# A change to a kernel

A Trainium2 kernel in raw Bass. Each change is traced through the code before it is run; then its result is given, and at the end why.

## The inputs

From the reference program:

~~~python
kernel_name = 'mk_xattn_ffn_d2_seqx_r8_758b27'
~~~

The reference program's inputs, by name, type and shape:

~~~text
x: float32 [32, 64, 512]
ctx_4096: float32 [32, 64, 512]
L0_ffn_lora_A: float32 [8, 16, 512]
L0_ffn_lora_B: float32 [8, 512, 16]
L0_ffn_W: float32 [512, 512]
L0_ffn_bias: float32 [512]
L0_ffn_lora_weights: float32 [8]
L1_xattn_Wq: float32 [512, 512]
L1_xattn_bq: float32 [512]
L1_xattn_Wk: float32 [512, 128]
L1_xattn_bk: float32 [128]
L1_xattn_Wv: float32 [512, 128]
L1_xattn_bv: float32 [128]
L1_xattn_Wo: float32 [512, 512]
L1_xattn_bo: float32 [512]
L1_ffn_gate_w: float32 [512, 8]
L1_ffn_up_w: float32 [512, 1024]
L1_ffn_down_w: float32 [1024, 512]
L1_ffn_fc1_w: float32 [512, 256]
L1_ffn_fc2_w: float32 [256, 512]
L1_ffn_expert_w: float32 [256, 256]
L1_ffn_ln_gamma: float32 [512]
L1_ffn_ln_beta: float32 [512]
~~~

## The kernel

This version passes the check below. Parts that the changes do not touch are left out, as marked.

~~~python
from contextlib import ExitStack
import concourse.bass as bass
import numpy as np
from concourse import mybir
ALU = mybir.AluOpType
ACT = mybir.ActivationFunctionType
AX = mybir.AxisListType
F32 = mybir.dt.float32
F32R = mybir.dt.float32r
BF16 = mybir.dt.bfloat16
P = 128
BATCHES, SEQ, D = 32, 64, 512
TOKENS = BATCHES * SEQ
NT = TOKENS // P
DC = D // P
TOP = 8
# ... lines 17 to 19 left out
KVW = NKV * HD
PAIRS = NKV // 2
# ... lines 22 to 27 stand in the diff
HEAD0, PAIR0, ONES0, HALF0 = IDENT0 + P, IDENT0 + 136, IDENT0 + 138, IDENT0 + 170
EPS0, MINUS0, SEL0 = HALF0 + 1, HALF0 + 2, HALF0 + 3
# ... lines 30 to 32 left out
def transform(n, inputs, swapped):
    h = n // 2
    m = np.zeros((inputs, n))
    s = np.arange(inputs)
# ... lines 37 to 55 left out
def constants():
# ... lines 57 to 59 left out
    for b in range(2):
        rows = slice(SEQ * b, SEQ * b + SEQ)
        plain = transform(SEQ, SEQ, False)
        dft[rows, Q0:Q0 + P] = np.concatenate([plain, plain], axis=1)
        dft[rows, K0:K0 + P] = np.concatenate([plain, transform(SEQ, SEQ, True)], axis=1)
        dft[rows, V0:V0 + P] = ends(transform(2 * SEQ, 2 * SEQ - 1, False))
        dft[rows, W0:W0 + P] = transform(2 * SEQ, SEQ, False)
        small[rows, ICORR0:ICORR0 + SEQ] = inverse(SEQ, SEQ, b, 1)
# ... lines 68 to 76 left out
    small[:, HALF0], small[:, EPS0], small[:, MINUS0] = -0.5, EPS, -1.0
    return dft.astype(np.float32), small.astype(np.float32)
# ... lines 79 to 88 stand in the diff
        def sb(name, shape, dt=F32, stack=ctx):
            return stack.enter_context(nc.sbuf_tensor(name, shape, dt))
# ... lines 91 to 93 left out
        ps_b = ctx.enter_context(nc.psum_tensor("ps_b", [P, 1024], F32))
        singles = [ctx.enter_context(nc.psum_tensor(f"bank{i}", [P, 512], F32)) for i in (4, 5)]
        wide = ctx.enter_context(nc.psum_tensor("wide", [P, 1024], F32))
        bank = [ps_a[:, 0:512], ps_a[:, 512:1024], ps_b[:, 0:512], ps_b[:, 512:1024],
                singles[0][:], singles[1][:], wide[:, 0:512], wide[:, 512:1024]]
        small = sb("small", [P, SEL0 - FIRST])
        ident = small[:, IDENT0 - FIRST:IDENT0 - FIRST + P]
# ... lines 101 to 107 left out
        gamma_all = sb("gamma_all", [P, D])
        beta_all = sb("beta_all", [P, D])
# ... lines 110 to 117 stand in the diff
            b_raw = sb("b_raw", [P, D], stack=tmp)
            b_t = sb("b_t", [P, D], stack=tmp)
# ... lines 120 to 123 left out
            gate_raw = sb("gate_raw", [P, DC, EXPERTS], stack=tmp)
# ... lines 125 to 129 left out
        xn3, ctx2, ct_h, ct_l, xt_h, xt_l = x_in, ctx_t, c_h, c_l, x_h, x_l
# ... lines 131 to 175 left out
        y_flat = y[:].rearrange("p g b q -> p (g b q)")
# ... lines 177 to 183 stand in the diff
        bn4, mv4, va4, rs4 = (sb(n, [P, w]) for n, w in (("bn4", 6), ("mv4", 2), ("va4", 1), ("rs4", 1)))
        bn5, mv5, va5, rs5 = (sb(n, [P, w]) for n, w in (("bn5", 6), ("mv5", 2), ("va5", 1), ("rs5", 1)))
# ... lines 186 to 195 stand in the diff
            stage_hi stage_lo
            nm1_s nb1_s nm2_s nb2_s x_loaded ctx_loaded res_loaded bn1_s mv1_s va1_s rs1_s xn1_s
            q_ps qf_s k_ps prod_s v_ps vf_s vsw_s corr_ps tops_s shift_s exp_s rep_s sum_s inv_s sub_s wgt_s
            wt_ps wt_s wf_ps prod2_s o_ps x1_s bn2_s mv2_s va2_s rs2_s xn2_s
            xt_ps xt_s ffn_ps x2_raw x2_res x2_s x2_stored x2_odd_stored""".split()
        S = {name: sem(name) for name in SEMS}
        x2_stored = (S["x2_stored"], S["x2_odd_stored"])
        block = ctx.enter_context(nc.Block())
        def cols(w, c, n):
            return w[:, c * n:(c + 1) * n]
        def rows(dram, t):
            return dram[bass.ts(t, P), :]
        LEAD = 3
        def pass1_loop(body, peeled=lambda i: None):
            for i in range(-LEAD, NT + 2):
                body(i)
                peeled(i)
        def live(t):
            return not isinstance(t, int) or 0 <= t < NT
        LEAD2 = 4
# ... lines 216 to 226 stand in the diff
                peeled(i)
            with eng.Fori(2, NT - LEAD2) as i:
                body(i)
            for i in range(NT - LEAD2, NT + 1):
                body(i)
        wo_v = wo.rearrange("(h g d) n -> h d g n", h=NKV, g=GROUPS)
# ... lines 233 to 238 left out
        WEIGHTS = {
            -2: ([(stage3, wq.rearrange("(c p) n -> p c n", p=P))], wq_h[:], wq_l[:]),
            -1: ([(stage3[HD * h:HD * (h + 1)], wo_v[h]) for h in range(NKV)], wo_h[:], wo_l[:]),
            0: ([(stage_kv[:, :, 0:KVW], wk.rearrange("(c p) n -> p c n", p=P)),
                 (stage_kv[:, :, KVW:2 * KVW], wv.rearrange("(c p) n -> p c n", p=P))], wkv_h[:], wkv_l[:]),
# ... lines 244 to 248 left out
        def staged_before(i):
            return isinstance(i, int) and i - 1 in WEIGHTS
        @block.sync
        def _(sp):
            sp.dma_start(small[:], small_in[:, FIRST:SEL0]).then_inc(S["const_in"], 16)
            sp.dma_start(x_in[:], rows(x_rows, 0)).then_inc(S["x_loaded"], 16)
            sp.dma_start(dft[:], dft_in).then_inc(S["dft_loaded"], 16)
            sp.dma_start(ctx_t[:], rows(ctx_rows, 0)).then_inc(S["ctx_loaded"], 16)
            sp.dma_start(first[:], small_in[:, 0:FIRST]).then_inc(S["first_in"], 16)
            sp.dma_start(a_raw[:], lora_a).then_inc(S["lora_in"], 16)
            sp.dma_start(b_raw[:], lora_bt).then_inc(S["lora_in"], 16)
            sp.dma_start(coef[:], lora_w).then_inc(S["lora_in"], 16)
            sp.dma_start(w0_sum[:], w0_t.rearrange("(c p) o -> p c o", p=P)).then_inc(S["lora_in"], 16)
            def load2(t):
                if live(t):
                    if isinstance(t, int) and t < 2:
                        sp.wait_ge(x2_stored[t], 16)
                        sp.wait_ge(S["xn1_s"], NT)
# ... lines 267 to 274 stand in the diff
                t = i + 1
                if live(t):
                    wait(sp, S["x1_s"], t)
                    sp.dma_start(x_res[:], rows(x_rows, t)).then_inc(S["res_loaded"], 16)
                t = i + 3
                if live(t) and t > 0:
                    sp.wait_ge(S["v_ps"], t)
                    sp.dma_start(ctx_t[:], rows(ctx_rows, t)).then_inc(S["ctx_loaded"], 16)
                if early(i, 1):
                    load2(1)
                t = i + 4
                if live(t):
                    sp.wait_ge(S["xn1_s"], t)
                    sp.dma_start(x_in[:], rows(x_rows, t)).then_inc(S["x_loaded"], 16)
# ... lines 289 to 293 left out
                if live(t):
                    sp.wait_ge(S["x2_s"], t + 1)
                    sp.dma_start(rows(x2_rows, t), x2s[t % 2][:]).then_inc(x2_stored[t % 2], 16)
            def peeled(i):
                if i == -3:
# ... lines 299 to 301 left out
                    sp.dma_start(gate_raw[:], gate_w.rearrange("(c p) n -> p c n", p=P)).then_inc(S["merge_in"], 16)
# ... lines 303 to 308 left out
            def body2(i):
# ... lines 310 to 312 left out
                if live(t):
                    wait(sp, S["x3_s"], t)
                    if isinstance(t, int) and t == 0:
                        sp.wait_ge(S["sel_s"], 3)
                    sp.dma_start(x2_res[:], rows(x2_rows, t)).then_inc(S["res2_loaded"], 16)
                t = i - 1
                if live(t):
                    sp.wait_ge(S["o_s"], t + 1)
                    sp.dma_start(rows(out_rows, t), z[:]).then_inc(S["out_stored"], 16)
            def peeled2(i):
                if i == 1 - LEAD2:
                    for stored in x2_stored:
                        sp.wait_ge(stored, 8 * NT)
# ... lines 326 to 333 left out
            sp.wait_ge(S["out_stored"], 16 * NT)
        @block.scalar
        def _(act):
            def stack(out, halves, parts):
                for part in parts:
                    for p in range(PAIRS):
                        last = act.activation(out[STACK * part:STACK * (part + 1), p, :],
                                              halves[STACK * p:STACK * (p + 1), :].bitcast(F32), ACT.Copy)
# ... lines 342 to 355 stand in the diff
                    act.wait_ge(S["xt_ps"], t + 1)
                    wait(act, S["ffn_ps"], t)
                    act.activation(x1t[:], bank[5], ACT.Copy).then_inc(S["xt_s"], 1)
                t = i + 2
                if live(t):
                    act.wait_ge(S["q_ps"], t + 1)
                    wait(act, S["prod_s"], t)
                    act.activation(qf[:], ps_a[:], ACT.Copy).then_inc(S["qf_s"], 1)
                if early(i):
                    context_high(0)
                t = i + 1
                if live(t):
                    act.wait_ge(S["wt_ps"], t + 1)
                    wait(act, S["wf_ps"], t)
                    act.activation(wt[:], bank[5], ACT.Copy).then_inc(S["wt_s"], 1)
                t = i
                if live(t):
                    act.wait_ge(S["nb2_s"], t + 1)
                    wait(act, S["xt_ps"], t)
                    act.activation(xn2[:], x1[t % 3][:], ACT.Identity, bias=nb2[:], scale=rs2[:]).then_inc(S["xn2_s"], 1)
                if staged_before(i):
# ... lines 377 to 380 left out
                    act.activation(target, stage[0][:, 0:target.shape[1]], ACT.Copy).then_inc(S["stage_hi"], 1)
                t = i + 2
                if live(t):
# ... lines 384 to 386 left out
                    act.activation(v[:, 0].rearrange("p b n -> p (b n)"), ps_b[:], ACT.Copy).then_inc(S["vf_s"], 1)
                    act.wait_ge(S["shift_s"], t + 1)
                    act.activation(weight[:], weight[:], ACT.Exp).then_inc(S["exp_s"], 1)
                t = i + 3
                if live(t):
                    act.wait_ge(S["nb1_s"], t + 1)
                    wait(act, S["q_ps"], t)
                    act.activation(xn1[:], x_in[:], ACT.Identity, bias=nb1[:], scale=rs1[:]).then_inc(S["xn1_s"], 1)
                t = i + 2
                if live(t):
                    act.activation(v[0:SEQ, 1].rearrange("p b n -> p (b n)"), ps_b[SEQ:P, :], ACT.Copy)
                    act.activation(v[SEQ:P, 1].rearrange("p b n -> p (b n)"), ps_b[0:SEQ, :], ACT.Copy
                                   ).then_inc(S["vsw_s"], 1)
                t = i - 1
                if live(t):
                    act.wait_ge(S["ffn_ps"], t + 1)
                    wait(act, x2_stored[t % 2], 16 * (t // 2))
                    act.activation(x2s[t % 2][:], bank[7], ACT.Copy).then_inc(S["x2_raw"], 1)
                if early(i):
                    query_high(0)
            def peeled(i):
                if i == -3:
                    act.wait_ge(S["lora_in"], 16 * 4)
                    act.activation(coef_scaled[:], coef[:], ACT.Copy, scale=float(LORA_SCALE)).then_inc(S["coef_ready"], 1)
                    act.wait_ge(S["coef_ready"], 1)
                    act.activation(b_t[:], b_raw[:], ACT.Copy, scale=coef_scaled[:]).then_inc(S["bt_ready"], 1)
                if i == -2:
                    for c in range(2):
                        act.wait_ge(S["ef_ps"], c + 1)
# ... lines 416 to 433 stand in the diff
                    act.wait_ge(S["qkt_ps"], t + 1)
                    wait(act, S["kbd_s"], 3 * t)
                    act.activation(kt_h[:], bank[1][:, 0:P], ACT.Copy).then_inc(S["kt_hi"], 1)
                    wait(act, S["qt_lo"], t)
                    act.activation(qt_h[:], bank[0], ACT.Copy).then_inc(S["qt_hi"], 1)
                    wait(act, S["g_ps"], 4 * t)
                    act.activation(qt_b[:], bank[0], ACT.Copy).then_inc(S["qt_bs"], 1)
                t = i
                if live(t):
                    act.wait_ge(S["ht_ps"], 2 * t + 1)
                    wait(act, S["dn_ps"], 2 * t)
                    act.activation(ht_h[:], bank[5], ACT.Copy).then_inc(S["ht_hi"], 1)
                    wait(act, S["o_s"], t)
                    act.wait_ge(S["x3b_s"], t + 1)
                    act.activation(x3c[:], x3b[:], ACT.Copy).then_inc(S["x3c_s"], 1)
                context_high(i + 4)
                t = i + 3
                if live(t):
                    if isinstance(t, int) and t == 0:
                        for stored in x2_stored:
                            act.wait_ge(stored, 8 * NT)
# ... lines 455 to 463 left out
                if live(t):
                    act.wait_ge(S["y_s"], 2 * t + 2)
                    wait(act, S["wo_ps"], t)
                    act.activation(y_h[:], y_flat, ACT.Copy).then_inc(S["y_hi"], 1)
# ... lines 468 to 473 left out
                if live(t):
# ... lines 475 to 477 left out
                    for c in range(2):
                        act.wait_ge(S["u_ps"], 2 * t + c + 1)
                        act.activation(act2[:, c * D:(c + 1) * D], bank[6 + c], ACT.Relu).then_inc(S["relu_s"], 1)
                t = i
                if live(t):
                    act.wait_ge(S["ht_ps"], 2 * t + 2)
                    act.wait_ge(S["dn_ps"], 2 * t + 1)
                    act.activation(ht_h[:], bank[5], ACT.Copy).then_inc(S["ht_hi"], 1)
                query_high(i + 4)
                t = i + 3
                if live(t):
# ... lines 489 to 491 left out
                    for p in range(PAIRS):
                        last = act.activation(q_stack[GUARD:GUARD + NKV, p, :], bank[1][0:NKV, :],
                                              ACT.Copy, scale=-1.0)
# ... lines 495 to 497 left out
                    act.activation(probs[:, 0].rearrange("p a b -> p (a b)"), wide[:], ACT.Exp, scale=HD ** -0.5
                                   ).then_inc(S["probs_s"], 1)
                if down_staged(i):
                    c = i + LEAD2 - 1
                    act.wait_ge(S["stage2_in"], 16 * (c + 1))
# ... lines 503 to 512 stand in the diff
                    act.activation(probs[:, 1].rearrange("p a b -> p (a b)"), wide[:], ACT.Exp, scale=HD ** -0.5
                                   ).then_inc(S["probs_s"], 1)
            pass2_loop(act, body2)
        @block.gpsimd
        def _(pool):
            def rstd(t, mv, var, rs, n):
                pool.wait_ge(S[f"mv{n}_s"], t + 1)
                pool.tensor_tensor(var[:], mv[:, 1:2], eps, ALU.add).then_inc(S[f"va{n}_s"], 1)
# ... lines 521 to 529 left out
            def body(i):
                t = i + 1
                if live(t):
# ... lines 533 to 535 left out
                    pool.tensor_tensor(wgt[:], weight[:, :, 0:SEQ], kept_not[:], ALU.subtract).then_inc(S["sub_s"], 1)
# ... lines 537 to 556 left out
                if live(t):
                    x2_t = x2s[t % 2]
                    pool.wait_ge(S["x2_raw"], t + 1)
                    pool.tensor_tensor(x2_t[:], x2_t[:], x1[t % 3][:], ALU.add).then_inc(S["x2_res"], 1)
                    pool.wait_ge(S["x2_res"], t + 1)
                    pool.tensor_tensor(x2_t[:], x2_t[:], b0_all[:], ALU.add).then_inc(S["x2_s"], 1)
            def low_half(i, part):
                hi, lo = WEIGHTS[i][1:]
# ... lines 565 to 570 left out
            pool.wait_ge(S["x2_s"], NT)
            heads = head_of.unsqueeze(2).to_broadcast([P, NKV, SEQ])
            def body2(i):
                t = i - 1
                if live(t):
# ... lines 576 to 579 left out
                    pool.tensor_tensor(z[:], z[:], x3c[:], ALU.add).then_inc(S["o_s"], 1)
# ... lines 581 to 594 left out
                if live(t):
                    pool.wait_ge(S["y_hi"], t + 1)
                    wait(pool, S["wo_ps"], t)
                    pool.tensor_tensor(y_l[:], y_flat, y_h[:].bitcast(F32),
                                       ALU.subtract).then_inc(S["y_lo"], 1)
                    pool.wait_ge(S["res2_loaded"], 16 * (t + 1))
                    pool.tensor_tensor(x2_res[:], x2_res[:], bo_all[:], ALU.add).then_inc(S["x2b_s"], 1)
                t = i + 1
                if live(t):
                    pool.wait_ge(S["x3_s"], t + 1)
                    wait(pool, S["x3c_s"], t)
                    pool.tensor_tensor(x3b[:], x3[:], beta_all[:], ALU.add).then_inc(S["x3b_s"], 1)
# ... lines 607 to 619 left out
                if live(t):
                    pool.wait_ge(S["relu_s"], 2 * t + 2)
                    pool.tensor_tensor(act2[:], act2[:], act2[:], ALU.mult).then_inc(S["h_s"], 1)
# ... lines 623 to 626 left out
        def wait_alone(eng, sem, value, done, times):
            value = value if isinstance(value, int) else eng.snap(eng.to_reg(value))
            eng.wait_ge(done, times)
            wait(eng, sem, value)
        @block.vector
        def _(dve):
            def context_low(t):
# ... lines 634 to 640 stand in the diff
                    wait_alone(dve, S["bn3_s"], t + 1, S["x_loaded"], 16)
                    dve.bn_aggr(mv3[:], bn3[:]).then_inc(S["mv3_s"], 1)
            def normalised(t):
                if live(t):
                    dve.wait_ge(S["rs3_s"], t + 1)
                    dve.tensor_scalar(xn3[:], xn3[:], mv3[:, 0:1], rs3[:], ALU.subtract, ALU.mult
                                      ).then_inc(S["xn3_s"], 1)
            def keys_values(t):
                if live(t):
                    dve.wait_ge(S["kv_ps"], t + 1)
                    wait(dve, S["qkt_ps"], t)
                    wait(dve, S["vbd_s"], t)
# ... lines 653 to 659 stand in the diff
                    dve.wait_ge(S["qy_ps"], t + 1)
                    wait(dve, S["qkt_ps"], t)
                    dve.tensor_tensor(q_sb[:].rearrange("p (g h d) -> p h g d", g=GROUPS, h=NKV),
                                      bank[0].rearrange("p (h g d) -> p h g d", g=GROUPS, h=NKV),
                                      bq_all[:].rearrange("p (h g d) -> p h g d", g=GROUPS, h=NKV), ALU.add
                                      ).then_inc(S["q_s"], 1)
            def body(i):
                t = i + 1
                if live(t):
# ... lines 669 to 673 left out
                    dve.tensor_reduce(total[:], weight[:, :, SEQ:], AX.X, ALU.add).then_inc(S["sum_s"], 1)
# ... lines 675 to 690 left out
                if live(t):
# ... lines 692 to 694 left out
                    dve.tensor_tensor(x1[t % 3][:], bank[6], x_res[:], ALU.add).then_inc(S["x1_s"], 1)
# ... lines 696 to 701 left out
                if live(t):
                    dve.wait_ge(S["x_loaded"], 16 * (t + 1))
# ... lines 704 to 710 left out
                if live(t):
# ... lines 712 to 719 left out
                    dve.tensor_tensor(weight[:, :, 0:SEQ], corr, best.to_broadcast([P, 2 * DC, SEQ]), ALU.subtract)
                    dve.tensor_tensor(weight[:, :, SEQ:], m8[:], best.to_broadcast([P, 2 * DC, TOP]), ALU.subtract
                                      ).then_inc(S["shift_s"], 1)
                t = i + 1
                if live(t):
                    dve.wait_ge(S["vsw_s"], t + 1)
# ... lines 726 to 730 left out
                if early(i):
                    keys_values(0)
            def peeled(i):
                if i == -2:
                    for c in range(DC):
                        dve.wait_ge(S["w0_ps"], c + 1)
                        dve.tensor_tensor(cols(w0_m, c, D), bank[6 + c % 2], w0_sum[:, c, :], ALU.add
# ... lines 738 to 750 stand in the diff
            dve.memset(vbd[:], 0.0).then_inc(S["vbd_zero"], 1)
            dve.memset(zero_col[:], 0.0).then_inc(S["vbd_zero"], 1)
            dve.wait_ge(S["vbd_zero"], 2)
            def maxima(t, groups):
                for g in groups:
                    dve.wait_ge(S["g_ps"], 4 * t + g + 1)
                    dve.tensor_reduce(gmax[:, NKV * g:NKV * (g + 1)],
                                      bank[g % 2].rearrange("p (h k) -> p h k", h=NKV), AX.X, ALU.max
                                      ).then_inc(S["gmax_s"], 1)
            def body2(i):
# ... lines 761 to 767 stand in the diff
                    dve.wait_ge(S["kt_hi"], t + 1)
                    wait(dve, S["kbd_s"], 3 * t)
                    dve.tensor_tensor(kt_l[:], bank[1][:, 0:P], kt_h[:].bitcast(F32), ALU.subtract).then_inc(S["kt_lo"], 1)
                    dve.wait_ge(S["qt_bs"], t + 1)
                    wait(dve, S["qs_s"], t)
                    dve.tensor_tensor(qt_l[:], bank[0], qt_h[:].bitcast(F32), ALU.subtract).then_inc(S["qt_lo"], 1)
                t = i
                if live(t):
                    dve.wait_ge(S["ht_hi"], 2 * t + 1)
                    wait(dve, S["dn_ps"], 2 * t)
                    dve.tensor_tensor(ht_l[:], bank[5], ht_h[:].bitcast(F32), ALU.subtract).then_inc(S["ht_lo"], 1)
                context_low(i + 4)
                t = i + 2
                if live(t):
                    wait(dve, S["wo_ps"], t)
                    for b in range(2):
                        part = bank[2 + b].rearrange("p (n g q) -> p n g q", n=2, g=GROUPS)
                        dve.wait_ge(S["pv_ps"], 2 * t + b + 1)
                        dve.reciprocal(y[:, :, b, :], part[:, 1]).then_inc(S["den_s"], 1)
# ... lines 787 to 802 stand in the diff
                    maxima(t, (0, 1))
                t = i + 2
                if live(t):
# ... lines 806 to 808 left out
                    dve.tensor_tensor(x3[:], bank[2], x2_res[:], ALU.add).then_inc(S["x3_s"], 1)
                    dve.wait_ge(S["x3_s"], t + 1)
                    dve.bn_stats(bn4[:], x3[:]).then_inc(S["bn4_s"], 1)
                    wait_alone(dve, S["bn4_s"], t + 1, S["x_loaded"], 16)
# ... lines 813 to 817 left out
                if live(t):
# ... lines 819 to 824 stand in the diff
                    wait(dve, S["t4_ps"], t)
                    dve.tensor_scalar(xn4[:], x3[:], mv4[:, 0:1], rs4[:], ALU.subtract, ALU.mult
                                      ).then_inc(S["xn4_s"], 1)
                t = i + 3
                if live(t):
                    wait(dve, S["pv_ps"], 2 * t)
                    dve.wait_ge(S["kv_s"], t + 1)
# ... lines 832 to 836 left out
                    if isinstance(t, int) and t == 0:
# ... lines 838 to 845 left out
                if live(t):
                    dve.wait_ge(S["dn_ps"], 2 * t + 2)
                    dve.wait_ge(S["routed_s"], t + 1)
                    wait(dve, S["out_stored"], 16 * t)
                    dve.tensor_tensor(z[:], bank[3], routed[:], ALU.add).then_inc(S["z_s"], 1)
                    dve.wait_ge(S["z_s"], t + 1)
                    dve.bn_stats(bn5[:], z[:]).then_inc(S["bn5_s"], 1)
                    wait_alone(dve, S["bn5_s"], t + 1, S["x_loaded"], 16)
                    dve.bn_aggr(mv5[:], bn5[:]).then_inc(S["mv5_s"], 1)
                queries(i + 4)
                if down_staged(i):
# ... lines 857 to 859 left out
                    dve.tensor_tensor(down_l[:, part], stage2[:], down_h[:, part].bitcast(F32), ALU.subtract
                                      ).then_inc(S["stage2_lo"], 1)
                t = i
                if live(t):
                    dve.wait_ge(S["rs5_s"], t + 1)
                    dve.tensor_scalar(z[:], z[:], mv5[:, 0:1], rs5[:], ALU.subtract, ALU.mult).then_inc(S["zn_s"], 1)
            pass2_loop(dve, body2)
        @block.tensor
        def _(pe):
            def split_product(out_ps, w_hi, w_lo, m_hi, m_lo, start, stop):
                pe.matmul(out_ps, w_hi, m_hi, start=start, stop=False)
                pe.matmul(out_ps, w_hi, m_lo, start=False, stop=False)
                return pe.matmul(out_ps, w_lo, m_hi, start=False, stop=stop)
# ... lines 873 to 888 stand in the diff
                    wait(pe, S["x3_s"], t - 1)
                    for c in range(DC):
                        last = split_product(bank[2][:, 0:2 * KVW], cols(ct_h, c, P), cols(ct_l, c, P),
                                             cols(wkv_h, c, 2 * KVW), cols(wkv_l, c, 2 * KVW), c == 0, c == DC - 1)
                    last.then_inc(S["kv_ps"], 1)
# ... lines 894 to 900 stand in the diff
                    pe.wait_ge(S["qx_lo"], t + 1)
                    wait(pe, S["gmax_s"], 4 * t)
                    for c in range(DC):
                        last = split_product(bank[0], cols(xt_h, c, P), cols(xt_l, c, P),
                                             cols(wq_h, c, D), cols(wq_l, c, D), c == 0, c == DC - 1)
                    last.then_inc(S["qy_ps"], 1)
            def transform(out_ps, col, src):
                for b in range(2):
                    k = slice(SEQ * b, SEQ * (b + 1))
                    last = pe.matmul(out_ps[:, D * b:D * (b + 1)], dft[k, col:col + P], src[k, :], start=True, stop=True)
                return last
            def body(i):
                t = i + 2
                if live(t):
                    pe.wait_ge(S["xn1_s"], t + 1)
                    wait(pe, S["prod2_s"], t - 1)
                    transform(ps_a, Q0, xn1).then_inc(S["q_ps"], 1)
# ... lines 918 to 925 stand in the diff
                    wait(pe, S["x1_s"], t)
# ... lines 927 to 934 left out
                if live(t):
                    pe.wait_ge(S["prod_s"], t + 1)
                    wait(pe, S["shift_s"], t)
# ... lines 938 to 943 left out
                if live(t):
                    pe.wait_ge(S["wgt_s"], t + 1)
                    wait(pe, S["xt_s"], i)
                    for c in range(DC):
                        last = pe.transpose(cols(bank[5], c, P), wgt[:, 2 * c:2 * c + 2, :].rearrange("p b s -> p (b s)"),
# ... lines 949 to 956 left out
                if live(t):
                    pe.wait_ge(S["wt_s"], t + 1)
                    wait(pe, S["qf_s"], min(t + 2, NT))
# ... lines 960 to 973 left out
                if live(t):
                    pe.wait_ge(S["xn2_s"], t + 1)
                    wait(pe, S["wt_s"], min(t + 2, NT))
# ... lines 977 to 979 left out
            def peeled(i):
                if i == -2:
                    pe.wait_ge(S["bt_ready"], 1)
                    for c in range(DC):
                        wait(pe, S["w0_add"], c - 1)
                        pe.matmul(bank[6 + c % 2], cols(a_raw, c, P), b_t[:], start=True, stop=True
# ... lines 986 to 1001 left out
                        last.then_inc(S["rt_ps"], 1)
# ... lines 1003 to 1010 stand in the diff
                    pe.wait_ge(S["xn4_s"], t + 1)
                    wait(pe, S["routed_s"], t)
                    for c in range(DC):
                        last = pe.transpose(cols(bank[4], c, P), cols(xn4, c, P), ident)
                    last.then_inc(S["t4_ps"], 1)
                t = i + 3
                if live(t):
                    pe.wait_ge(S["q_s"], t + 1)
                    pe.wait_ge(S["kv_s"], t + 1)
                    wait(pe, S["ngm_s"], t)
                    for g in range(GROUPS):
                        pe.transpose(cols(bank[0], g, P), cols(q_sb, g, P), ident)
                    pe.transpose(bank[1][:, 0:P], kv_sb[:, 0:KVW], ident).then_inc(S["qkt_ps"], 1)
                t = i
                if live(t):
                    pe.wait_ge(S["h_s"], t + 1)
                    wait(pe, S["qx_lo"], capped(1, t + 4))
# ... lines 1028 to 1034 stand in the diff
                    wait(pe, S["kv_s"], capped(1, t + 2))
                    wait(pe, S["z_s"], t - 2)
                    for b in range(2):
                        pe.wait_ge(S["probs_s"], 2 * t + b + 1)
# ... lines 1039 to 1044 left out
                t = i + 1
                if live(t):
# ... lines 1047 to 1066 stand in the diff
                                         qt_b[:, P * g + SEQ * b:P * g + SEQ * (b + 1)], kbd_b[:, b, :],
                                         start=True, stop=True)
                    last.then_inc(S["g_ps"], 1)
                def down(t, part):
                    for c in range(DC):
                        last = split_product(bank[3], cols(ht_h, c, P), cols(ht_l, c, P),
                                             cols(down_h, DC * part + c, D), cols(down_l, DC * part + c, D),
# ... lines 1074 to 1084 left out
                if live(t):
                    if isinstance(t, int) and t == 0:
                        pe.wait_ge(S["stage2_lo"], 2)
                    pe.wait_ge(S["ht_lo"], 2 * t + 1)
                    wait(pe, S["y_s"], capped(2, t + 3))
                    down(t, 0)
                t = i + 2
                if live(t):
                    pe.wait_ge(S["y_lo"], t + 1)
                    for g in range(GROUPS):
                        last = split_product(bank[2], cols(y_h, g, P), cols(y_l, g, P),
                                             cols(wo_h, g, D), cols(wo_l, g, D), g == 0, g == GROUPS - 1)
                    last.then_inc(S["wo_ps"], 1)
                t = i
                if live(t):
                    for c in range(DC):
                        last = pe.transpose(cols(bank[5], c, P), cols(act2, DC + c, P), ident)
                    last.then_inc(S["ht_ps"], 1)
                t = i + 3
                if live(t):
                    for g in (2, 3):
                        pe.wait_ge(S["gmax_s"], 4 * t + g - 1)
# ... lines 1107 to 1117 stand in the diff
                    pe.wait_ge(S["gmax_s"], 4 * t + 4)
                    for g in range(GROUPS):
                        last = pe.transpose(bank[1][0:NKV, P * g:P * (g + 1)], cols(gmax, g, NKV), ident)
# ... lines 1121 to 1132 left out
                if live(t):
# ... lines 1134 to 1137 left out
                    wait(pe, S["relu_s"], 2 * (t - 1))
                    scores(t, 0)
                queries(i + 4)
                t = i + 3
                if live(t):
# ... lines 1143 to 1149 stand in the diff
def kernel(**inputs):
    import numpy as _np
    import concourse.bacc as _bacc
    from concourse import mybir as _mybir
    from concourse.bass_utils import run_bass_kernel_spmd as _run
    nc = _bacc.Bacc("TRN2", target_bir_lowering=False, num_devices=1)
# ... lines 1156 to 1161 stand in the diff
    laid["L0_ffn_W"] = _np.asarray(inputs["L0_ffn_W"]).T
    laid["L1_ffn_fc1_w"] = _np.asarray(inputs["L1_ffn_fc1_w"]).T
    laid["L1_ffn_expert_w"] = _np.asarray(inputs["L1_ffn_expert_w"]).T
    named = [(name, _np.ascontiguousarray(laid[name])) for name in _INS] + [("dft", dft), ("small", small)]
# ... lines 1166 to 1169 left out
    build(nc, *args, out)
    return _run(nc, [arrays], core_ids=[0]).results[0]["out"]
~~~

## The check

Each version is built for the chip and then run in the instruction-level simulator with its race detector on. The run must end, and the outputs must be finite and agree with the reference within bounds. A version can fail by a data race, a semaphore race, a deadlock, NaN or inf, wrong values, a read of memory that it has not written, or a refusal by the build. The simulator fills memory that was never written with NaN and refuses most reads of bytes that still belong to an earlier tile.

## Change 1, to the kernel above

~~~diff
--- before.py
+++ after.py
@@ -22,6 +22,7 @@
 INNER, LAT, EXPERTS = 1024, 256, 8
 IC = INNER // P
 EPS = 1e-5
+HALF = D // 2
 Q0, K0, V0, W0, DFT = 0, P, 2 * P, 3 * P, 4 * P
 ICORR0, IOUT0, FIRST = 0, SEQ, 3 * SEQ
 IDENT0 = FIRST
@@ -79,10 +80,11 @@
 def wait(eng, sem, value):
     if not (isinstance(value, int) and value <= 0):
         eng.wait_ge(sem, value)
-def build(nc, x, ctx_in, lora_a, lora_bt, w0_t, b0, lora_w, wq, bq, wk, bk, wv, bv, wo, bo,
+def build(nc, x, ctx_in, ctx_tr, lora_a, lora_bt, w0_t, b0, lora_w, wq, bq, wk, bk, wv, bv, wo, bo,
           gate_w, up_w, down_w, fc1_wt, fc2_w, expert_t, gamma, beta, dft_in, small_in, out):
     x_rows = x.rearrange("b s d -> (b s) d")
     ctx_rows = ctx_in.rearrange("b s d -> (b s) d")
+    turned_rows = ctx_tr.rearrange("t p c n -> (t p) (c n)")
     out_rows = out.rearrange("b s d -> (b s) d")
     x2_rows = nc.dram_tensor("x2_rows", [TOKENS, D], F32, kind="Internal").ap()
     with ExitStack() as ctx:
@@ -110,8 +112,7 @@
         wq_h, wq_l = sb("wq_h", [P, DC * D], F32R), sb("wq_l", [P, DC * D], F32R)
         wkv_h, wkv_l = sb("wkv_h", [P, DC * 2 * KVW], F32R), sb("wkv_l", [P, DC * 2 * KVW], F32R)
         wo_h, wo_l = sb("wo_h", [P, DC * D], F32R), sb("wo_l", [P, DC * D], F32R)
-        rt_h, rt_l = sb("rt_h", [P, DC * D], F32R), sb("rt_l", [P, DC * D], F32R)
-        gate_hl = sb("gate_hl", [P, DC, 2, EXPERTS], F32R)
+        rt_h, rt_l = sb("rt_h", [P, DC, D + EXPERTS], F32R), sb("rt_l", [P, DC, D + EXPERTS], F32R)
         with ExitStack() as tmp:
             w0_sum = sb("w0_sum", [P, DC, D], stack=tmp)
             a_raw = sb("a_raw", [P, D], stack=tmp)
@@ -177,7 +178,7 @@
         y_h = sb("y_h", [P, D], F32R)
         x2_res, x3, x3b, x3c, xn4 = (sb(n, [P, D]) for n in ("x2_res", "x3", "x3b", "x3c", "xn4"))
         t4_h, t4_l = sb("t4_h", [P, D], F32R), sb("t4_l", [P, D], F32R)
-        logits, lg, rw = sb("logits", [P, EXPERTS]), sb("lg", [P, TOP]), sb("rw", [P, 1])
+        lg, rw = sb("lg", [P, TOP]), sb("rw", [P, 1])
         stage2 = sb("stage2", [P, INNER + 2 * D])
         act2, routed, z = stage2[:, 0:INNER], stage2[:, INNER:INNER + D], stage2[:, INNER + D:]
         ht_h, ht_l = sb("ht_h", [P, D], F32R), sb("ht_l", [P, D], F32R)
@@ -186,10 +187,10 @@
         SEMS = """stage2_in stage2_hi stage2_lo vbd_zero
             tile_loaded ctx2_loaded res2_loaded out_stored
             bn3_s mv3_s va3_s rs3_s xn3_s bn4_s mv4_s va4_s rs4_s xn4_s bn5_s mv5_s va5_s rs5_s zn_s
-            ct_ps ct_hi ct_lo kv_ps kv_s qx_ps qx_hi qx_lo qy_ps q_s
+            ct_hi ct_lo kv_ps kv_s qx_ps qx_hi qx_lo qy_ps q_s
             sel_in sel_s qs_s kp_s qkt_ps kt_hi kt_lo qt_hi qt_lo qt_bs kbd_s vbd_s g_ps gmax_s gmt_ps ngm_s s_ps probs_s
             pv_ps den_s y_s y_hi y_lo wo_ps x2b_s x3_s x3b_s x3c_s
-            t4_ps t4_hi t4_lo u_ps relu_s h_s gate_ps lg_s top_s rw_s rt_out_ps routed_s
+            t4_ps t4_hi t4_lo u_ps relu_s h_s top_s rw_s rt_out_ps routed_s
             ht_ps ht_hi ht_lo dn_ps z_s zg_s o_s
             const_in dft_loaded first_in merge_in lora_in bcast_in stage_in gate_split
             coef_ready bt_ready ef_ps ef_ready w0_ps w0_add rt_ps rt_hi rt_lo
@@ -216,11 +217,12 @@
         EARLY = NT - 2
         def early(i, later=0):
             return isinstance(i, int) and i == EARLY + later
-        def turned_bank(t, bank_of_ctx):
-            first_tile = isinstance(t, int) and t == 0
-            return bank[(3 if first_tile else 7) if bank_of_ctx else (4 if first_tile else 5)]
+        def turned_bank(t):
+            return bank[4 if isinstance(t, int) and t == 0 else 5]
         def down_staged(i):
             return isinstance(i, int) and i < 3 - LEAD2
+        def capped(n, t):
+            return n * (min(max(t, 0), NT) if isinstance(t, int) else t)
         def pass2_loop(eng, body, peeled=lambda i: None):
             for i in range(1 - LEAD2, 2):
                 body(i)
@@ -267,8 +269,8 @@
                         sp.wait_ge(S["v_ps"], NT)
                     wait(sp, S["qx_ps"], t)
                     sp.dma_start(xn3[:], rows(x2_rows, t)).then_inc(S["tile_loaded"], 16)
-                    wait(sp, S["ct_ps"], t)
-                    sp.dma_start(ctx2[:], rows(ctx_rows, t)).then_inc(S["ctx2_loaded"], 16)
+                    wait(sp, S["ct_lo"], t)
+                    sp.dma_start(ctx2[:], rows(turned_rows, t)).then_inc(S["ctx2_loaded"], 16)
             def body(i):
                 if early(i):
                     load2(0)
@@ -342,14 +344,14 @@
                 return last
             def context_high(t):
                 if live(t):
-                    act.wait_ge(S["ct_ps"], t + 1)
+                    act.wait_ge(S["ctx2_loaded"], 16 * (t + 1))
                     wait(act, S["kv_ps"], t)
-                    act.activation(ct_h[:], turned_bank(t, True), ACT.Copy).then_inc(S["ct_hi"], 1)
+                    act.activation(ct_h[:], ctx2[:], ACT.Copy).then_inc(S["ct_hi"], 1)
             def query_high(t):
                 if live(t):
                     act.wait_ge(S["qx_ps"], t + 1)
                     wait(act, S["qy_ps"], t)
-                    act.activation(xt_h[:], turned_bank(t, False), ACT.Copy).then_inc(S["qx_hi"], 1)
+                    act.activation(xt_h[:], turned_bank(t), ACT.Copy).then_inc(S["qx_hi"], 1)
             def body(i):
                 t = i - 1
                 if live(t):
@@ -416,18 +418,18 @@
                         act.activation(ex_fc2[:, c, :], bank[6 + c], ACT.Copy).then_inc(S["ef_ready"], 1)
                 if i == -1:
                     act.wait_ge(S["merge_in"], 64)
-                    act.activation(gate_hl[:, :, 0, :], gate_raw[:], ACT.Copy).then_inc(S["gate_split"], 1)
+                    act.activation(rt_h[:, :, D:], gate_raw[:], ACT.Copy).then_inc(S["gate_split"], 1)
                 if i in (-1, 0):
                     for c in (2 * (i + 1), 2 * (i + 1) + 1):
                         act.wait_ge(S["rt_ps"], c + 1)
-                        act.activation(rt_h[:, c * D:(c + 1) * D], bank[6 + c % 2], ACT.Copy).then_inc(S["rt_hi"], 1)
+                        act.activation(rt_h[:, c, 0:D], bank[6 + c % 2], ACT.Copy).then_inc(S["rt_hi"], 1)
             pass1_loop(body, peeled)
             act.wait_ge(S["x2_s"], NT)
             def body2(i):
                 t = i + 1
                 if live(t):
                     act.wait_ge(S["t4_ps"], t + 1)
-                    wait(act, S["rt_out_ps"], t)
+                    wait(act, S["rt_out_ps"], 2 * t)
                     act.activation(t4_h[:], bank[4], ACT.Copy).then_inc(S["t4_hi"], 1)
                 t = i + 3
                 if live(t):
@@ -503,10 +505,12 @@
                     act.activation(down_h[:, DC * D * c:DC * D * (c + 1)], stage2[:], ACT.Copy).then_inc(S["stage2_hi"], 1)
                 t = i + 1
                 if live(t):
-                    act.wait_ge(S["rt_out_ps"], t + 1)
+                    act.wait_ge(S["rt_out_ps"], 2 * t + 2)
+                    wait(act, S["kv_s"], capped(1, t + 4))
                     act.wait_ge(S["rw_s"], t + 1)
                     wait(act, S["z_s"], t)
-                    act.activation(routed[:], bank[4], ACT.Copy, scale=rw[:]).then_inc(S["routed_s"], 1)
+                    act.activation(routed[:, HALF:], bank[4][:, 0:HALF], ACT.Copy, scale=rw[:])
+                    act.activation(routed[:, 0:HALF], bank[2][:, HALF:], ACT.Copy, scale=rw[:]).then_inc(S["routed_s"], 1)
                 t = i + 3
                 if live(t):
                     act.wait_ge(S["s_ps"], 2 * t + 2)
@@ -634,7 +638,7 @@
                 if live(t):
                     dve.wait_ge(S["ct_hi"], t + 1)
                     wait(dve, S["kv_ps"], t)
-                    dve.tensor_tensor(ct_l[:], turned_bank(t, True), ct_h[:].bitcast(F32), ALU.subtract
+                    dve.tensor_tensor(ct_l[:], ctx2[:], ct_h[:].bitcast(F32), ALU.subtract
                                       ).then_inc(S["ct_lo"], 1)
                     dve.wait_ge(S["tile_loaded"], 16 * (t + 1))
                     dve.bn_stats(bn3[:], xn3[:]).then_inc(S["bn3_s"], 1)
@@ -653,7 +657,7 @@
                     dve.tensor_tensor(kv_sb[:], bank[2][:, 0:2 * KVW], bkv_all[:], ALU.add).then_inc(S["kv_s"], 1)
                     dve.wait_ge(S["qx_hi"], t + 1)
                     wait(dve, S["qy_ps"], t)
-                    dve.tensor_tensor(xt_l[:], turned_bank(t, False), xt_h[:].bitcast(F32), ALU.subtract
+                    dve.tensor_tensor(xt_l[:], turned_bank(t), xt_h[:].bitcast(F32), ALU.subtract
                                       ).then_inc(S["qx_lo"], 1)
             def queries(t):
                 if live(t):
@@ -738,13 +742,13 @@
                                           ).then_inc(S["w0_add"], 1)
                 if i == -1:
                     dve.wait_ge(S["gate_split"], 1)
-                    dve.tensor_tensor(gate_hl[:, :, 1, :], gate_raw[:], gate_hl[:, :, 0, :].bitcast(F32), ALU.subtract
+                    dve.tensor_tensor(rt_l[:, :, D:], gate_raw[:], rt_h[:, :, D:].bitcast(F32), ALU.subtract
                                       ).then_inc(S["gate_split"], 1)
                 if i in (-1, 0):
                     for c in (2 * (i + 1), 2 * (i + 1) + 1):
                         dve.wait_ge(S["rt_hi"], c + 1)
-                        dve.tensor_tensor(rt_l[:, c * D:(c + 1) * D], bank[6 + c % 2],
-                                          rt_h[:, c * D:(c + 1) * D].bitcast(F32), ALU.subtract
+                        dve.tensor_tensor(rt_l[:, c, 0:D], bank[6 + c % 2],
+                                          rt_h[:, c, 0:D].bitcast(F32), ALU.subtract
                                           ).then_inc(S["rt_lo"], 1)
             pass1_loop(body, peeled)
             dve.wait_ge(S["x2_s"], NT)
@@ -761,7 +765,7 @@
                 t = i + 1
                 if live(t):
                     dve.wait_ge(S["t4_hi"], t + 1)
-                    wait(dve, S["rt_out_ps"], t)
+                    wait(dve, S["rt_out_ps"], 2 * t)
                     dve.tensor_tensor(t4_l[:], bank[4], t4_h[:].bitcast(F32), ALU.subtract).then_inc(S["t4_lo"], 1)
                 t = i + 3
                 if live(t):
@@ -787,16 +791,6 @@
                         dve.wait_ge(S["den_s"], 2 * t + b + 1)
                         dve.tensor_tensor(y[:, :, b, :], part[:, 0], y[:, :, b, :], ALU.mult).then_inc(S["y_s"], 1)
                 normalised(i + 4)
-                t = i + 1
-                if live(t):
-                    dve.wait_ge(S["gate_ps"], t + 1)
-                    dve.tensor_reduce(logits[:], bank[4][:, 0:2 * EXPERTS].rearrange("p (a e) -> p e a", a=2),
-                                      AX.X, ALU.add).then_inc(S["lg_s"], 1)
-                    wait_alone(dve, S["lg_s"], t + 1, S["x_loaded"], 16)
-                    dve.max(lg[:], logits[:]).then_inc(S["top_s"], 1)
-                    dve.wait_ge(S["top_s"], t + 1)
-                    wait(dve, S["routed_s"], t)
-                    dve.tensor_tensor(rw[:], lg[:, 0:1], lg[:, 1:2], ALU.add).then_inc(S["rw_s"], 1)
                 t = i + 3
                 if live(t):
                     wait(dve, S["gmt_ps"], t)
@@ -819,6 +813,13 @@
                     dve.wait_ge(S["ht_hi"], 2 * t + 2)
                     dve.wait_ge(S["dn_ps"], 2 * t + 1)
                     dve.tensor_tensor(ht_l[:], bank[5], ht_h[:].bitcast(F32), ALU.subtract).then_inc(S["ht_lo"], 1)
+                t = i + 1
+                if live(t):
+                    wait_alone(dve, S["rt_out_ps"], 2 * t + 1, S["x_loaded"], 16)
+                    dve.max(lg[:], bank[4][:, HALF:HALF + EXPERTS]).then_inc(S["top_s"], 1)
+                    dve.wait_ge(S["top_s"], t + 1)
+                    wait(dve, S["routed_s"], t)
+                    dve.tensor_tensor(rw[:], lg[:, 0:1], lg[:, 1:2], ALU.add).then_inc(S["rw_s"], 1)
                 t = i + 2
                 if live(t):
                     dve.wait_ge(S["rs4_s"], t + 1)
@@ -873,16 +874,6 @@
             pe.wait_ge(S["const_in"], 16)
             pe.wait_ge(S["first_in"], 16)
             pe.wait_ge(S["dft_loaded"], 16)
-            def turn_context(t):
-                if live(t):
-                    pe.wait_ge(S["ctx2_loaded"], 16 * (t + 1))
-                    wait(pe, S["probs_s"], 2 * (t - 1))
-                    if isinstance(t, int) and t == 0:
-                        pe.wait_ge(S["vsw_s"], NT)
-                        pe.wait_ge(S["shift_s"], NT)
-                    for c in range(DC):
-                        last = pe.transpose(cols(turned_bank(t, True), c, P), cols(ctx2, c, P), ident)
-                    last.then_inc(S["ct_ps"], 1)
             def keys_values(t):
                 if live(t):
                     pe.wait_ge(S["ct_lo"], t + 1)
@@ -894,7 +885,7 @@
                     pe.wait_ge(S["xn3_s"], t + 1)
                     wait(pe, S["ht_lo"], 2 * (t - 3))
                     for c in range(DC):
-                        last = pe.transpose(cols(turned_bank(t, False), c, P), cols(xn3, c, P), ident)
+                        last = pe.transpose(cols(turned_bank(t), c, P), cols(xn3, c, P), ident)
                     last.then_inc(S["qx_ps"], 1)
             def queries(t):
                 if live(t):
@@ -918,8 +909,6 @@
                     pe.wait_ge(S["ctx_loaded"], 16 * (t + 1))
                     wait(pe, S["vsw_s"], t)
                     transform(ps_b, K0, ctx_t).then_inc(S["k_ps"], 1)
-                if early(i):
-                    turn_context(0)
                 t = i
                 if live(t):
                     pe.wait_ge(S["prod2_s"], t + 1)
@@ -1003,8 +992,6 @@
             pass1_loop(body, peeled)
             pe.wait_ge(S["x2_s"], NT)
             pe.wait_ge(S["stage_lo"], 2 * len(WEIGHTS))
-            def capped(n, t):
-                return n * (min(max(t, 0), NT) if isinstance(t, int) else t)
             def body2(i):
                 t = i + 1
                 if live(t):
@@ -1028,7 +1015,6 @@
                     for c in range(DC):
                         last = pe.transpose(cols(bank[5], c, P), cols(act2, c, P), ident)
                     last.then_inc(S["ht_ps"], 1)
-                turn_context(i + 4)
                 t = i + 2
                 if live(t):
                     pe.wait_ge(S["vbd_s"], t + 1)
@@ -1047,20 +1033,11 @@
                     pe.wait_ge(S["t4_lo"], t + 1)
                     wait(pe, S["probs_s"], capped(2, t + 2))
                     for n in range(2):
-                        if n == 1:
-                            wait(pe, S["ct_lo"], capped(1, t + 4))
                         for c in range(DC):
                             w = slice(INNER * c + D * n, INNER * c + D * (n + 1))
                             last = split_product(bank[6 + n], cols(t4_h, c, P), cols(t4_l, c, P),
                                                  up_h[:, w], up_l[:, w], c == 0, c == DC - 1)
                         last.then_inc(S["u_ps"], 1)
-                    for c in range(DC):
-                        pe.matmul(bank[4][:, 0:2 * EXPERTS], cols(t4_h, c, P),
-                                  gate_hl[:, c].rearrange("p a e -> p (a e)"), start=(c == 0), stop=False,
-                                  skip_group_check=True)
-                        last = pe.matmul(bank[4][:, 0:EXPERTS], cols(t4_l, c, P), gate_hl[:, c, 0, :],
-                                         start=False, stop=(c == DC - 1), skip_group_check=True)
-                    last.then_inc(S["gate_ps"], 1)
                 def rough_scores(t, g):
                     for b in range(2):
                         last = pe.matmul(bank[g % 2][SEQ * b:SEQ * (b + 1), :],
@@ -1107,11 +1084,13 @@
                         rough_scores(t, g)
                 t = i + 1
                 if live(t):
-                    pe.wait_ge(S["lg_s"], t + 1)
-                    for c in range(DC):
-                        last = split_product(bank[4], cols(t4_h, c, P), cols(t4_l, c, P),
-                                             cols(rt_h, c, D), cols(rt_l, c, D), c == 0, c == DC - 1)
-                    last.then_inc(S["rt_out_ps"], 1)
+                    for lo, hi, out_ps in ((HALF, D + EXPERTS, bank[4]), (0, HALF, bank[2][:, HALF:])):
+                        if lo == 0:
+                            wait(pe, S["x3_s"], capped(1, t + 2))
+                        for c in range(DC):
+                            last = split_product(out_ps[:, 0:hi - lo], cols(t4_h, c, P), cols(t4_l, c, P),
+                                                 rt_h[:, c, lo:hi], rt_l[:, c, lo:hi], c == 0, c == DC - 1)
+                        last.then_inc(S["rt_out_ps"], 1)
                 keys_values(i + 4)
                 t = i + 3
                 if live(t):
@@ -1143,7 +1122,7 @@
                     pe.wait_ge(S["probs_s"], 2 * t + 1)
                     scores(t, 1)
             pass2_loop(pe, body2)
-_INS = ["x", "ctx_4096", "L0_ffn_lora_A", "L0_ffn_lora_B", "L0_ffn_W", "L0_ffn_bias", "L0_ffn_lora_weights",
+_INS = ["x", "ctx_4096", "ctx_turned", "L0_ffn_lora_A", "L0_ffn_lora_B", "L0_ffn_W", "L0_ffn_bias", "L0_ffn_lora_weights",
         "L1_xattn_Wq", "L1_xattn_bq", "L1_xattn_Wk", "L1_xattn_bk", "L1_xattn_Wv", "L1_xattn_bv",
         "L1_xattn_Wo", "L1_xattn_bo", "L1_ffn_gate_w", "L1_ffn_up_w", "L1_ffn_down_w", "L1_ffn_fc1_w",
         "L1_ffn_fc2_w", "L1_ffn_expert_w", "L1_ffn_ln_gamma", "L1_ffn_ln_beta"]
@@ -1156,6 +1135,7 @@
     arrays, args = {}, []
     dft, small = constants()
     laid = dict(inputs)
+    laid["ctx_turned"] = _np.asarray(inputs["ctx_4096"]).reshape(NT, P, DC, P).transpose(0, 3, 2, 1)
     laid["L0_ffn_lora_A"] = _np.asarray(inputs["L0_ffn_lora_A"]).reshape(ADAPT * RANK, D)
     laid["L0_ffn_lora_B"] = _np.asarray(inputs["L0_ffn_lora_B"]).transpose(0, 2, 1).reshape(ADAPT * RANK, D)
     laid["L0_ffn_lora_weights"] = _np.repeat(_np.asarray(inputs["L0_ffn_lora_weights"]), RANK)[:, None]
~~~

### Trace

1. Hunks in order.
- `HALF = 256`.
- `build` gains `ctx_tr`, viewed as `turned_rows` [2048, 512].
- `rt_h`/`rt_l` become [P, 4, 520] and absorb `gate_hl`; `logits` goes.
- Semaphores `ct_ps`, `gate_ps` and `lg_s` go.
- `turned_bank` loses its context branch; `capped` moves outward.
- `load2` loads turned rows into `ctx2` behind `ct_lo`.
- ACT and DVE split `ctx2` directly from SBUF.
- The gate split writes `rt_*[:, :, D:]`; the rt split writes `[:, c, 0:D]`.
- `rt_out_ps` counts two per tile.
- `routed` is built from bank 4 columns 0:256 and bank 2 columns 256:512, with a new `kv_s` wait.
- The DVE top-2 block moves after the second `ht_lo` and reads bank 4 columns 256:264.
- PE loses `turn_context`, the gate matmuls, and the `ct_lo` and `lg_s` waits. rt is now two groups.
- `_INS` and `laid` gain `ctx_turned`.

2. Layout of the new input. The reshape to (16, 128, 4, 128) gives [t, token, c, p]. `transpose(0, 3, 2, 1)` gives [t, p, c, token], matching "t p c n". Row p, column 128c+n holds feature 128c+p of token n. The old transposes put the same value in `cols(..., c, P)`. In both `_INS` and the signature the new argument is third. The array passes through `ascontiguousarray`. Values agree.

3. Space. `gate_hl` took 4·2·8 = 64 words. The new width adds 32 words to each of `rt_h` and `rt_l`, also 64, and `logits` frees 8. No growth.

4. Is `ctx2` overwritten while still read? For tile t, `wait(sp, S["ct_lo"], t)` means DVE has finished tile t-1's subtraction. That subtraction waited on `ct_hi`, so ACT's read is done as well. For t=0, `sp.wait_ge(S["v_ps"], NT)` covers pass 1's last PE read of `ctx_t`. ACT waits for `ctx2_loaded` 16(t+1), and DVE inherits that through `ct_hi`. `ct_h`/`ct_l` are guarded against the previous keys-and-values matmuls by `wait(..., S["kv_ps"], t)`. Both DVE operands are SBUF tensors over all 128 partitions.

5. Can the `load2` wait lock? `load2(1)` runs at i=15 and needs `ct_lo` 1. ACT issues `context_high(0)` at i=14, after `load2(0)`. DVE's early call is in lines left out. For t≥1, `context_low` needs `ct_hi` and an older `kv_ps`, neither of which needs the next load. No cycle shows.

6. Waits removed with `turn_context`. At t=0 PE lost `vsw_s` NT and `shift_s` NT. Does `keys_values(0)` then write bank 2 before ACT's last copies out of `ps_b`? It waits `ct_lo` 1, hence `ct_hi` 1. ACT's context copy at i=14 is queued behind the swapped `v` copies of i=13, and the Trainium skill's TensorE and PSUM pages call the ScalarE and VectorE queues strict FIFO. The increment of that later ACT instruction therefore follows those copies. DVE's shift at i=13 likewise precedes `ct_lo`. The query transposes into bank 4 wait for `xn3_s`, a later DVE result. In pass 2 the lost `probs_s` 2(i+3) is met again by the next block, which waits 2(i+2)+b+1, ending at 2i+6. Closed on the printed side. Whether `c_h` shares storage with anything in pass 1 is in lines left out.

7. Bank 7 no longer holds context, so the `ct_lo` wait before `bank[6 + n]` has nothing left to protect. `probs_s` capped(2, t+2) still covers the score readers.

8. Bank 4. PE's first group covers rt columns 256:520, width 264, at bank columns 0:264. That is 256 outputs plus eight logits, within 512. Its old contents were read before `t4_lo`, which PE has waited for. The three-part product gives the same hi·hi + hi·lo + lo·hi logit sum as before. The start and stop flags enclose one whole region. `dve.max` waits `rt_out_ps` 2t+1, while PE's second group is in bank 2. ACT reads bank 4 only after `rw_s`, and `rw` waited on `top_s`, so the two engines do not collide. Next iteration's transposes into bank 4 wait for `routed_s`.

9. Bank 2, middle trip i=5. PE writes `wo` for tile 7; DVE reads it into `x3` (`x3_s` = 8). The second rt group, t=6, waits capped(1, 8) = 8 and writes columns 256:512. Then `keys_values(9)` writes columns 0:256. Does its start flag spoil the routed half? The skill's PSUM page says `first_mm` clears bits over the bank and leaves data; the rt group is already complete. ACT then waits capped(1, 10) = 10, so DVE has read tile 9's keys and values. At i=6 PE first waits `routed_s` 7 before its probability products reach bank 2. No overlap.

10. Ends. At i=-1, t=0: the PE wait is `x3_s` 2 (tiles 0 and 1 done by then) and the ACT wait is `kv_s` 4 (tile 3, same iteration). At i=13 and 14 both cap at 16. After i=14 no bank 2 writer is live: at i=15, t=i+2 is 17 and `keys_values` gets 19. The missing `routed_s` wait there costs nothing.

11. Does the new `kv_s` wait deadlock? ACT already waits `z_s` t at this place. Everything DVE issues after z is printed except 857 to 859 inside `down_staged`, so `keys_values(i+4)` is issued before z. It needs `kv_ps`, older `qkt_ps`/`vbd_s`/`qy_ps`, and `qx_hi`, which ACT issues before routed. PE's kv group needs `x3_s` i+3, which the rt group waits for too. z for tile i needs routed of tile i, made one iteration earlier. At i=-1 there is no z, and the same DVE order holds.

12. Moved max block. DVE has issued `x3` before it, so PE's second group can proceed. The first group needs rough scores, which follow `maxima(t, (0, 1))`, also earlier. `xn4`, behind it, serves the next iteration. No cycle.

13. Counts. `t4_h` and `t4_l` wait 2t, both groups of the previous tile. ACT waits 2t+2. `lg`, `rw` and `routed` keep `top_s`, `routed_s` and `z_s`. `rt_h` half 256:512 goes to `routed[:, HALF:]` and 0:256 to `routed[:, 0:HALF]`, the right way round. The two ACT copies share one increment on the second, sound in FIFO order.

14. Legality. `dve.max` takes eight fp32 PSUM elements. The gate slices are [P, 4, 8] on both sides. PE writes only PSUM.

15. Weighing: no fault emerged. The riskiest access is ACT's read of bank 2 beside the keys-and-values group. `wait(act, S["kv_s"], capped(1, t + 4))` closes its near side, and PE's `wait(pe, S["routed_s"], t)` at the next iteration's top closes the far side. What remains uncertain lies in unprinted lines. The version is expected to pass.

Verdict before the run: it passes the check (chance of passing: 87 in 100).

### Result

The version passed the check. It also gave the right result on a Trainium2 chip.

## Why change 1 passed

A near version failed with a data race:

~~~text
PsumBankConflict: PSUM bank conflict (core 0): Activation READ(ps_b) and the earlier DVE READ(ps_b) both use PSUM bank 2, partitions 0-31, and nothing orders them: the earlier instruction is DVE instruction #523 and engine Activation is only synchronized with DVE instructions through #517.
Prior Instruction I-3059 : DVE TensorTensor wait:S[vbd_s]>=3 out=[dt.float32@xn1_set:[[512, 128], [1, 256]]] in=[dt.float32@ps_b_set:[[1024, 128], [1, 256]], dt.float32@bkv_all_set:[[256, 128], [1, 256]]] op=AluOpType.add  update:S[kv_s]++1
[cut]
~~~

From that version to this one:

~~~diff
--- before.py
+++ after.py
@@ -222,4 +222,6 @@
         def down_staged(i):
             return isinstance(i, int) and i < 3 - LEAD2
+        def capped(n, t):
+            return n * (min(max(t, 0), NT) if isinstance(t, int) else t)
         def pass2_loop(eng, body, peeled=lambda i: None):
             for i in range(1 - LEAD2, 2):
@@ -505,4 +507,5 @@
                 if live(t):
                     act.wait_ge(S["rt_out_ps"], 2 * t + 2)
+                    wait(act, S["kv_s"], capped(1, t + 4))
                     act.wait_ge(S["rw_s"], t + 1)
                     wait(act, S["z_s"], t)
@@ -990,6 +993,4 @@
             pe.wait_ge(S["x2_s"], NT)
             pe.wait_ge(S["stage_lo"], 2 * len(WEIGHTS))
-            def capped(n, t):
-                return n * (min(max(t, 0), NT) if isinstance(t, int) else t)
             def body2(i):
                 t = i + 1
~~~

The riskiest place is bank 2 late in `body2`. ACT reads `bank[2][:, HALF:]` into `routed` for tile t=i+1, while PE's `keys_values(i+4)` writes columns 0:256 of that bank and DVE then reads them into `kv_sb`. Disjoint columns do not help. The PSUM page says that two different engines on one bank and 32-partition quadrant collide, reads against reads included.

`wait(act, S["kv_s"], capped(1, t + 4))` keeps the copy behind DVE's read, and through that read's `kv_ps` wait behind PE's group. Later writers of bank 2 come after PE's `wait(pe, S["routed_s"], t)` in the next iteration.

The near version lacks only this wait; moving `capped` outward makes it callable from ACT. Its message names the DVE add of `bkv_all` with `wait:S[vbd_s]>=3`, so `keys_values(3)` at i=-1. The Activation READ is likely the second `routed` copy of tile 0, for which the added value is capped(1, 4) = 4. In that version ACT waited there on `rt_out_ps`, `rw_s` and, from tile 1 on, `z_s`; for tile 0 the `z_s` value is 0 and `wait` issues nothing. The DVE increment of `rw_s` comes before the `kv_sb` add, which fits "only synchronized with DVE instructions through #517" against #523 (likely).

The trace in hindsight. Step 9 decided it: at i=5, t=6, ACT waits capped(1, 10) = 10, which is DVE's `kv_s` for tile 9, and PE waits `routed_s` 7 at i=6. Step 10's value 4 at i=-1 matches the place of the near version's message.



Step 6 (storage of `c_h`, and the trip of DVE's shift), step 5 (DVE's early call) and step 11 (`keys_values(i+4)` before z, inferred by exclusion) rested on left-out lines. The pass settles for the simulator that these give no race or deadlock there; the stated chip run gave the right result.

To carry over. When a result is moved into the unused columns of a PSUM bank that another engine still reads, check that a wait orders the two engines' accesses by bank and quadrant, reads against reads included, since disjoint columns do not separate them.
